# A change to a kernel

A Trainium2 kernel in raw Bass. Each change is traced through the code before it is run; then its result is given, and at the end why.

## The inputs

The reference program's inputs, by name, type and shape:

~~~text
x: float32 [4, 256, 48, 48]
L0_conv_w1: float32 [128, 256, 7, 7]
L0_conv_b1: float32 [128]
L0_conv_w2: float32 [49, 128, 1, 1]
L0_conv_b2: float32 [49]
L0_conv_bn_gamma: float32 [49]
L0_conv_bn_beta: float32 [49]
L0_conv_bn_mean: float32 [49]
L0_conv_bn_var: float32 [49]
L0_ffn_Wr: float32 [256, 8]
L0_ffn_br: float32 [8]
L0_ffn_W1: float32 [8, 256, 512]
L0_ffn_b1: float32 [8, 512]
L0_ffn_W2: float32 [8, 512, 256]
L0_ffn_b2: float32 [8, 256]
L0_ffn_gamma: float32 [256]
L0_ffn_beta: float32 [256]
~~~

## The kernel

This version passes the check below. Parts that the changes do not touch are left out, as marked.

~~~python
from contextlib import ExitStack
import concourse.bass as bass
from concourse import mybir
from concourse.bass import ds
ALU = mybir.AluOpType
ACT = mybir.ActivationFunctionType
F32 = mybir.dt.float32
F32R = mybir.dt.float32r
F16 = mybir.dt.float16
U32 = mybir.dt.uint32
AX = mybir.AxisListType
P = 128
B, C, HH, WW = 4, 256, 48, 48
KS = 7
ROWS = [3, 0, 1, 2, 4, 5, 6]
TAPS = KS * KS
SIDE = HH // 2
IMGS = B * 4
PIX = SIDE * SIDE
N = IMGS * PIX
SB = N // B
CC = C // P
CMID = 128
TR = 4
TT = TR * SIDE
NT = SIDE // TR
BI = IMGS // B
MO = 6
TILES = SIDE // MO
# ... lines 30 to 36 left out
OG = 16
# ... lines 38 to 40 left out
EPAD = 66
# ... lines 42 to 48 left out
    def __init__(self, eng, sem, run, per, first=0):
        self.eng, self.sem, self.base, self.n = eng, sem, run * per, first
# ... lines 51 to 63 left out
def is_first(q):
    return isinstance(q, int) and q == 0
# ... lines 66 to 70 left out
def later(b, m, by, per):
    if m + by < per:
        return b, m + by
    return None if isinstance(b, int) and b == B - 1 else (b + 1, m + by - per)
# ... lines 75 to 111 left out
def conv_phase(nc, xt, w1g, b1, w2, b2, bn_gamma, bn_beta, bn_mean, bn_var, ident_d, data_d, tap_d, xn_d, attn_d):
# ... lines 113 to 119 left out
    XBUFS = 3
    POOL_SET = 3
    BACK = [float(v) for v in toom_tables()[2]]
    with ExitStack() as ctx:
        def sb(name, shape, dt):
            return ctx.enter_context(nc.sbuf_tensor(name, shape, dt))
        def ps(name, shape):
            return ctx.enter_context(nc.psum_tensor(name, shape, F32))
        def sem(name):
            return ctx.enter_context(nc.semaphore(name))
# ... lines 130 to 135 left out
        ident = sb("ident", [P, P], F32)
# ... lines 137 to 140 left out
        ve = sb("ve", [TT, 2, NT], F32)
        nmean = sb("nmean1", [TT, 2, NT], F32)
        shift = sb("shift1", [TT, 2, NT], F32)
        rstd = sb("rstd", [TT, 2, NT], F32)
        mhalf = sb("mhalf", [TT, NT], F32)
# ... lines 146 to 185 left out
        rstd_step = sem("rstd_step1")
# ... lines 187 to 232 left out
        def _(sp):
            def load_x(n):
# ... lines 235 to 238 left out
                src = xt[n * PIX:(n + 1) * PIX, :].rearrange("(t p) c -> p t c", p=TT)
                sp.dma_start(xa[:, s], src).then_inc(x_loaded[s], 16)
            def store_xn(n):
                s = n % XBUFS
                sp.wait_ge(xn_ready, n + 1)
                dst = xn_d[n * PIX:(n + 1) * PIX, :].rearrange("(t p) c -> p t c", p=TT)
                sp.dma_start(dst, xa[:, s]).then_inc(xn_stored[s], 16)
            def store_attn(n):
                sp.wait_ge(alo_ready, 2 * (n + 1))
                sp.dma_start(attn_d[:, :, n * PIX:(n + 1) * PIX], aTs[:, n % 2]).then_inc(at_stored[n % 2], 16)
# ... lines 249 to 252 left out
            sp.dma_start(ident[:, :], ident_d).then_inc(id_loaded, 16)
# ... lines 254 to 265 left out
            for b in range(B):
                n, last = BI * (b + 1), BI * (b - 1)
# ... lines 268 to 276 left out
            for s in range(XBUFS):
                sp.wait_ge(xn_stored[s], 16 * len(range(s, IMGS, XBUFS)))
            for i in range(2):
                sp.wait_ge(at_stored[i], 16 * IMGS // 2)
        @block.gpsimd
        def _(pool):
            nc.gpsimd.memset(mhalf[:, :], -0.5).then_inc(set_up, 1)
# ... lines 284 to 286 left out
            def rsqrt(n):
# ... lines 288 to 290 left out
                nc.gpsimd.tensor_tensor(rstd[:, n % 2], ve[:, n % 2], mhalf[:, :], ALU.pow).then_inc(rstd_step, 1)
                pool.wait_ge(rstd_step, 2 * n + 1)
                nc.gpsimd.tensor_tensor(shift[:, n % 2], nmean[:, n % 2], rstd[:, n % 2],
                                        ALU.mult).then_inc(rstd_step, 1)
# ... lines 295 to 298 left out
            nc.gpsimd.tensor_tensor(bnp[:, 6:7], bnp[:, 5:6], mhalf[0:TAPS, 0:1], ALU.pow).then_inc(bn_rstd, 1)
# ... lines 300 to 302 left out
        def _(act):
            def normalise_x(n):
                act.wait_ge(rstd_step, 2 * (n + 1))
                for t in range(NT):
                    last = nc.scalar.activation(xa[:, n % XBUFS, t, :], xa[:, n % XBUFS, t, :], ACT.Identity,
                                                bias=shift[:, n % 2, t:t + 1], scale=rstd[:, n % 2, t:t + 1])
                last.then_inc(xn_ready, 1)
# ... lines 310 to 324 left out
            def copy_m(b, p):
# ... lines 326 to 330 left out
                nc.scalar.activation(msb[:, p % 2, :], pM[:, (NP * b + 2 * p) % 3, 0:BW], ACT.Copy,
                                     scale=BACK[2 * p]).then_inc(m_copied, 1)
            def relu(b, i):
                act.wait_ge(y_step, (b + 1) * Y_STEPS)
                k = ydata[:, i * PIX:(i + 1) * PIX]
                nc.scalar.activation(k, k, ACT.Relu, bias=b1s[:, 0:1], scale=back_w[:, 0:1]).then_inc(k1_ready, 1)
# ... lines 337 to 392 left out
        def _(dve):
# ... lines 394 to 416 left out
            def tap_scale(pair):
                if pair == 0:
                    dve.wait_ge(id_loaded, 16)
                for a in range(2):
                    dve.wait_ge(mag_ready, 2 * pair + a + 1)
                    nc.vector.tensor_scalar(dg[:, a, :], ident[0:OG * KS, 0:OG * KS], mags[:, 2 * pair + a:2 * pair + a + 1], None,
                                            ALU.mult).then_inc(mags_spread, 1)
# ... lines 424 to 472 left out
            def shift_logits(b, i):
                s = Steps(dve, sm_step, b, SM_STEPS, SHIFTED[i] - 3)
                L = l_bank(b, i)[0:TT, 0:NT * TAPS].rearrange("p (t k) -> p t k", t=NT)
# ... lines 476 to 484 left out
            def normalise(b, i):
                s = Steps(dve, sm_step, b, SM_STEPS, NORMED[i] - 4)
                dve.wait_ge(exp_ready, BI * b + i + 1)
                s.did(nc.vector.tensor_reduce(sm[:, i, :], Et[:, i], AX.X, ALU.add))
                s.settle()
                s.did(nc.vector.reciprocal(sm[:, i, :], sm[:, i, :]))
                s.settle()
                s.did(nc.vector.tensor_scalar(sm[:, i, :], sm[:, i, :], ATT_SCALE, None, ALU.mult))
                s.settle()
                s.did(tt(Et[:, i], Et[:, i], sm[:, i, :, None].broadcast_to([TT, NT, TAPS]), ALU.mult))
                s.at(NORMED[i])
# ... lines 496 to 559 left out
        def _(pe):
            def turn_v(m):
# ... lines 562 to 566 left out
                for r in range(2):
                    last = nc.tensor.matmul(v_in(m)[:, :, r * TR * TILES:(r + 1) * TR * TILES],
                                            xa[:, n % XBUFS, 2 * g + r, c * P:(c + 1) * P], Td[:, :],
                                            start=True, stop=True)
                last.then_inc(v_turned, 1)
            def turn_u(u):
# ... lines 573 to 577 left out
                for z in range(2):
                    piece = 2 * (u % U_PAIR) + z
                    c, row = piece // KS, ROWS[piece % KS]
                    for a in range(2):
                        last = nc.tensor.matmul(u_in(u)[:, z, :, a * OG:(a + 1) * OG],
                                                wst[2 * pair + a][:, row * C + c * P:row * C + (c + 1) * P],
                                                Gs[:, pair % 2, :], start=True, stop=True)
                last.then_inc(u_turned, 1)
# ... lines 586 to 596 left out
            def conv(b, k, c):
# ... lines 598 to 611 left out
                for piece in range(c * KS, (c + 1) * KS):
                    for hi_u, hi_v in ((0, 0), (0, 1), (1, 0)):
                        last = product(b, k, piece, hi_u, hi_v, piece == 0 and hi_u + hi_v == 0,
                                       piece == PIECES - 1 and hi_u == 1)
                if c == CC - 1:
                    last.then_inc(m_ready, 1)
            def logits(b, i):
# ... lines 619 to 623 left out
                L = l_bank(b, i)[0:TT, 0:NT * TAPS]
                nc.tensor.matmul(L, ones[0:1, 0:TT], brow[:, :, :].rearrange("p t k -> p (t k)"),
                                 start=True, stop=False)
                for t in range(NT):
                    at = i * PIX + t * TT
                    last = nc.tensor.matmul(L[:, t * TAPS:(t + 1) * TAPS], ydata[:, at:at + TT], w2T[:, :],
                                            start=False, stop=(t == NT - 1))
                last.then_inc(logits_ready, 1)
            def turn_a(b, i):
# ... lines 633 to 638 left out
                for h in range(2):
                    for t in range(3):
                        at = (3 * h + t) * TAPS
                        last = nc.tensor.transpose(a_bank(b, i, h)[0:EPAD, t * TT:(t + 1) * TT],
                                                   E[:, i, at:at + EPAD], ident[0:TT, 0:TT])
                    last.then_inc(aT_ready, 1)
# ... lines 645 to 649 left out
            for pair in range(PAIRS_OG):
# ... lines 651 to 656 left out
                if pair == 0:
                    pe.wait_ge(bn_step, BN_STEPS)
                    nc.tensor.transpose(pL[:, 0:TAPS], w2s[:, :], ident[0:TAPS, 0:TAPS]).then_inc(w2_turned, 1)
                    nc.tensor.transpose(pL[0:1, P:P + TAPS], bnp[:, 0:1], ident[0:TAPS, 0:TAPS]).then_inc(w2_turned, 1)
# ... lines 661 to 676 left out
BROWS = 5
TB = BROWS * SIDE
NB = -(-SIDE // BROWS)
TL = PIX - (NB - 1) * TB
# ... lines 681 to 686 left out
SBANKS, OBANKS = 3, 4
SPREAD_SLOTS = SIDE // SLOT
T_SUMS = (NB + 1) // 2
T_STEPS = T_SUMS + 2 * NB + 2
def window(d, h, w):
    return TB * d - SIDE * (h - R) - (w - R)
G0 = -min(window(d, h, SIDE - 1) for d, h in HHS)
GW = G0 + max(window(d, h, 0) for d, h in HHS) + TB
def spread_table():
    import numpy as np
    g = np.zeros((2, TAPS, len(EDGE) + 1, GW), np.float16)
    for v, w in enumerate([SIDE // 2] + EDGE):
        for ki in range(KS):
            for kj in range(KS):
# ... lines 701 to 707 stand in the diff
        def sem(name):
            return ctx.enter_context(nc.semaphore(name))
        G = sb("G", list(spread_d.shape), F16)
        aT = sb("aT", [2 * TAPS, N], F16)
        A = sb("A", [TB, BLK, 2, IMGS, NB, TB], F16)
        xr = sb("xr", [TB, 2, NB, C], F32)
        xn = sb("xn", [TB, 2, NB, C], F32)
        X = sb("X", [TB, XB, 2, NB, C], F16)
        ts_ = sb("ts", [TB, 2, NB, C], F32)
        tn = sb("tn", [TB, 2, NB, C], F32)
        acc = sb("acc", [TB, 2, NB, C], F32)
        ones = sb("ones2", [TB, 1], F32)
# ... lines 720 to 728 stand in the diff
        pC = ctx.enter_context(nc.psum_tensor("pC", [P, 512], F32))
        g_loaded = sem("g_loaded")
        c_loaded = sem("c_loaded")
# ... lines 732 to 743 left out
        t_step = sem("t_step")
        rstd_step = sem("rstd_step")
        tn_ready = sem("tn_ready")
# ... lines 747 to 754 stand in the diff
            return NB if (NB - 1) * BROWS + h < SIDE else NB - 1
        def rows_of(t):
            return TB if t < NB - 1 else TL
        def summed(n):
            return (BI - 1) * (n // BI) + max(n % BI, 1)
        def halves(dram, n, tile):
            at = n * PIX
            whole = dram[at:at + (NB - 1) * TB, :].rearrange("(t p) c -> p t c", p=TB)
            return (whole, tile[:, 0:NB - 1, :]), (dram[at + (NB - 1) * TB:at + PIX, :], tile[0:TL, NB - 1, :])
        block = ctx.enter_context(nc.Block())
        @block.sync
        def _(sp):
            def load_xn(n):
                if n >= 2:
                    sp.wait_ge(xlo_ready, n - 1)
                for src, dst in halves(xn_d, n, xn[:, n % 2]):
                    sp.dma_start(dst, src).then_inc(xn_loaded[n % 2], 16)
            def load_x(n):
                if n >= 2:
                    sp.wait_ge(t_step, (n - 2) * T_STEPS + T_SUMS)
                for src, dst in halves(xt, n, xr[:, n % 2]):
                    sp.dma_start(dst, src).then_inc(xr_loaded[n % 2], 16)
            for hl in range(2):
                sp.dma_start(aT[hl * TAPS:(hl + 1) * TAPS, :], attn_d[:, hl, :]).then_inc(at_loaded, 16)
# ... lines 779 to 781 left out
            for dst, src in const_loads:
                sp.dma_start(dst, src).then_inc(c_loaded, 16)
            for n in range(2, 4):
                load_xn(n)
            for n in range(2, IMGS):
# ... lines 787 to 796 stand in the diff
            nc.gpsimd.memset(ones[:, :], 1.0).then_inc(set_up, 1)
            for a in range(2):
                nc.gpsimd.memset(A[:, 0, a, :, :, R * SIDE:TB], 0.0).then_inc(a_zeroed, 1)
# ... lines 800 to 812 stand in the diff
                pool.wait_ge(tn_ready, n + 1)
                if n % BI == 1 and b >= 2:
                    pool.wait_ge(sums_ready, b - 1)
                a = acc[:, b % 2]
                first = tn[:, (n - 1) % 2] if n % BI == 1 else a
                nc.gpsimd.tensor_tensor(a, first, tn[:, n % 2], ALU.add).then_inc(acc_step, 1)
            for n in range(IMGS):
                scale(n)
                if n % BI != 1 and n > 0:
                    accumulate(n - 1)
            accumulate(IMGS - 1)
# ... lines 824 to 827 left out
        def spread_from(u):
            nb = blocks_of(ITEMS[u][1])
            return pS[0:TB, u % SBANKS, 0:SLOT * IMGS * nb].rearrange("p (w n t) -> p n t w", w=SLOT, t=nb)
        @block.scalar
        def _(act):
            act.dma_start(G[:, :, :], spread_d).then_inc(g_loaded, 16)
# ... lines 834 to 838 left out
                    act.wait_ge(o_ready, T_SUMS * (n - XB + 1))
                nc.scalar.copy(X[:, n % XB, 0], xn[:, n % 2]).then_inc(xhi_ready, 1)
            def store(n):
# ... lines 842 to 864 stand in the diff
                if u in (NU // 3, 2 * NU // 3):
                    x_high(u // (NU // 3) - 1)
            for n in range(IMGS):
                store(n)
# ... lines 869 to 875 stand in the diff
                nc.vector.memset(xn[96:TB, s, NB - 1, :], 0.0).then_inc(pads_set, 1)
            nc.vector.memset(mv[96:TB, NB - 1, :], 0.0).then_inc(pads_set, 1)
            for s in range(2):
                nc.vector.memset(tn[96:TB, s, NB - 1, :], 0.0).then_inc(pads_set, 1)
# ... lines 880 to 883 left out
            def sums(n):
                s = Steps(dve, t_step, n, T_STEPS)
                dve.wait_ge(xr_loaded[n % 2], 32 * (n // 2 + 1))
                if n >= 2:
                    dve.wait_ge(t_stored[n % 2], 32 * (n // 2))
                    dve.wait_ge(tn_ready, n - 1)
                for u in range(T_SUMS):
                    dve.wait_ge(o_ready, T_SUMS * n + u + 1)
                    rows, end = rows_of(2 * u), min(2 * u + 2, NB)
                    s.did(nc.vector.scalar_tensor_tensor(
                        ts_[0:rows, n % 2, 2 * u:end, :].rearrange("p t c -> p (t c)"),
                        pO[0:rows, (T_SUMS * n + u) % OBANKS, 0:(end - 2 * u) * C], 1.0 / ATT_SCALE,
                        xr[0:rows, n % 2, 2 * u:end, :].rearrange("p t c -> p (t c)"), ALU.mult, ALU.add))
                s.at(T_SUMS)
            def statistics(n):
                s = Steps(dve, t_step, n, T_STEPS, T_SUMS)
                s.settle()
                for t in range(NB):
                    rows = rows_of(t)
                    s.did(nc.vector.bn_stats(st[0:rows, t, :], ts_[0:rows, n % 2, t, :]))
                s.settle()
                for t in range(NB):
                    rows = rows_of(t)
                    s.did(nc.vector.bn_aggr(mv[0:rows, t, :], st[0:rows, t, :]))
                s.settle()
                after(dve, rstd_step, 2 * n)
# ... lines 910 to 915 stand in the diff
                if u in (NU // 3 + 2, 2 * NU // 3 + 2):
                    x_low((u - 2) // (NU // 3) - 1)
            dve.wait_ge(pads_set, 3)
            for n in range(IMGS):
                sums(n)
# ... lines 921 to 926 stand in the diff
            nc.vector.tensor_scalar(means, total, 1.0 / SB, None, ALU.mult).then_inc(mean_ready, 1)
            dve.wait_ge(mean_ready, 1)
        @block.tensor
        def _(pe):
            pe.wait_ge(g_loaded, 16)
            aTv = aT[:, :].rearrange("p (i x) -> p i x", i=IMGS)
            def spread_taps(u):
# ... lines 934 to 937 left out
                for w in range(k * SLOT, (k + 1) * SLOT):
                    at = window(d, h, w) + G0
                    v = 1 + EDGE.index(w) if w in EDGE else 0
                    o = (w % SLOT) * IMGS * nb
                    first = h * SIDE + w % MO * TILES + w // MO
                    last = nc.tensor.matmul(pS[0:TB, u % SBANKS, o:o + IMGS * nb], G[:, v, at:at + TB],
                                            aTv[:, :, first:first + (nb - 1) * TB + 1:TB], start=True, stop=True)
                last.then_inc(spread, 1)
            def attend(n):
                pe.wait_ge(xlo_ready, n + 1)
                for u in range(T_SUMS):
# ... lines 949 to 951 left out
                    for t in range(2 * u, min(2 * u + 2, NB)):
                        terms = [(d, a, x) for d in (-1, 0, 1) if 0 <= t + d < NB
                                 for a, x in ((0, 0), (0, 1), (1, 0))]
                        for k, (d, a, x) in enumerate(terms):
                            ki, ko = rows_of(t + d), rows_of(t)
                            last = nc.tensor.matmul(
                                pO[0:ko, (T_SUMS * n + u) % OBANKS, (t % 2) * C:(t % 2 + 1) * C],
# ... lines 959 to 965 stand in the diff
                    for t in range(NB):
                        last = nc.tensor.matmul(pC[:, at:at + 1], acc[:, b % 2, t, c * P:(c + 1) * P], ones[:, :],
                                                start=(t == 0), stop=(t == NB - 1))
                last.then_inc(sums_ready, 1)
            pe.wait_ge(at_loaded, 32)
            for u in range(NU):
# ... lines 972 to 981 stand in the diff
CAPACITY = float(-(-N * 5 // (4 * EXPERTS)))
CT = 3
CN = CT * P
# ... lines 985 to 993 stand in the diff
            return ctx.enter_context(nc.sbuf_tensor(name, shape, dt))
        def sem(name):
            return ctx.enter_context(nc.semaphore(name))
# ... lines 997 to 1009 left out
        w1l = sb("w1l", [P, TOPK, CC, FH], F32R)
        w2h = sb("w2h", [P, TOPK, FB, C], F32R)
# ... lines 1012 to 1018 stand in the diff
        xh = sb("xh", [P, 2, CC, CN], F32R)
        xl = sb("xl", [P, 2, CC, CN], F32R)
        gf = sb("gf", [P, 2, CN], F32)
        gh = sb("gh", [P, 2, JB, CN], F32R)
        gl = sb("gl", [P, 2, JB, CN], F32R)
        z = sb("z", [P, CT, C], F32)
        o = sb("o", [P, 2, CT, C], F32)
        spare = sb("spare3", [1, 1], F32)
        st = sb("st3", [P, CT, 6], F32)
        mv = sb("mv3", [P, CT, 2], F32)
# ... lines 1029 to 1034 stand in the diff
        c_set = sem("c_set")
        r_pe = sem("r_pe")
        r_step = sem("r_step")
# ... lines 1038 to 1041 left out
        w2_loaded = sem("w2_loaded")
        w1hi_ready = sem("w1hi_ready")
        w2hi_ready = sem("w2hi_ready")
# ... lines 1045 to 1052 stand in the diff
        h_ready = sem("h_ready")
        gelu_done = sem("gelu_done")
        g_step = sem("g_step")
        y_ready = sem("y_ready3")
        bias_added = sem("bias_added")
        z_step = sem("z_step")
        rstd_ready = sem("rstd_ready3")
        out_stored = [sem(f"out_stored{s}") for s in range(2)]
        block = ctx.enter_context(nc.Block())
# ... lines 1062 to 1074 stand in the diff
                sp.dma_start(out[ds(n * CN, CN), :].rearrange("(t p) c -> p t c", p=P),
                             o[:, s]).then_inc(out_stored[s], 16)
            def load_experts(b):
                if not is_first(b):
                    sp.wait_ge(row_loaded, 16 * (B - 1))
                    sp.wait_ge(w2_step, 2 * b)
                chosen = [sp.value_load(idx[0:1, k:k + 1] if is_first(b) else irow[0:1, ds(TOPK * b + k, 1)],
                                        min_val=0, max_val=EXPERTS - 1) for k in range(TOPK)]
                for k, e in enumerate(chosen):
                    sp.dma_start(w1r[:, k], ew1[ds(e, 1)].rearrange("e (c p) f -> p (e c) f", p=P)
                                 ).then_inc(w1_loaded[k], 16)
                for k, e in enumerate(chosen):
                    sp.dma_start(b1r[:, k], ew_b(eb1, e)).then_inc(b_loaded, 16)
                    sp.dma_start(b2r[:, k], eb2[ds(e, 1), :].broadcast_to([P, C])).then_inc(b_loaded, 16)
                for k, e in enumerate(chosen):
                    sp.dma_start(w2r[:, k], ew2[ds(e, 1)].rearrange("e (f p) c -> p (e f) c", p=P)
# ... lines 1091 to 1107 stand in the diff
            batch_loop(sp, body)
            for s in range(2):
                sp.wait_ge(out_stored[s], 16 * B * CHUNKS // 2)
        @block.gpsimd
        def _(pool):
            nc.gpsimd.memset(ones[:, :], 1.0).then_inc(c_set, 1)
            nc.gpsimd.memset(mhalf[:, :], -0.5).then_inc(c_set, 1)
            pool.wait_ge(c_set, 2)
            def add_bias(b, m):
# ... lines 1117 to 1129 stand in the diff
                pool.wait_ge(z_step, n * Z_ALL + Z_VE)
                nc.gpsimd.tensor_tensor(rstd[:, :], ve[:, :], mhalf[:, :], ALU.pow).then_inc(rstd_ready, 1)
            add_bias(0, 0)
            def body(b):
                for m in range(CHUNKS):
                    if later(b, m, 1, CHUNKS):
                        add_bias(*later(b, m, 1, CHUNKS))
# ... lines 1137 to 1139 left out
        def _(act):
# ... lines 1141 to 1146 left out
            def split_w1(b):
                if not is_first(b):
# ... lines 1149 to 1152 left out
            def split_w2(b):
                act.wait_ge(w2_loaded, 32 * (b + 1))
                if not is_first(b):
                    act.wait_ge(y_ready, CT * CHUNKS * b)
                for k in range(TOPK):
                    nc.scalar.activation(w2h[:, k], w2r[:, k], ACT.Copy,
                                         scale=wbc[:, ds(TOPK * b + k, 1)]).then_inc(w2hi_ready, 1)
            def take_x(b, m):
                n, s = CHUNKS * b + m, m % 2
                act.wait_ge(x_turned, 2 * (n + 1))
                if not (is_first(b) and m < 2):
                    act.wait_ge(h_ready, JB * (n - 1))
                nc.scalar.copy(xh[:, s], pT[:, :, 0:CN]).then_inc(xh_ready, 1)
            def gelus(b, m):
                n, s = CHUNKS * b + m, m % 2
                if not (is_first(b) and m < 2):
                    act.wait_ge(y_ready, CT * (n - 1))
                for j in range(JB):
                    act.wait_ge(h_ready, JB * n + j + 1)
                    if not (is_first(b) and m == 0 and j < 2):
                        act.wait_ge(g_step, JB * n + j - 1)
                    for dst in (gf[:, j % 2, :], gh[:, s, j, :]):
# ... lines 1175 to 1180 stand in the diff
            gelus(0, 0)
# ... lines 1182 to 1187 stand in the diff
                        split_w2(b)
                    if later(b, m, 1, CHUNKS):
# ... lines 1190 to 1195 stand in the diff
                        split_w1(b + 1)
            batch_loop(act, body)
        @block.vector
        def _(dve):
# ... lines 1200 to 1204 left out
            def softmax_shift(src, dst, col):
                do(nc.vector.tensor_reduce(rc[:, col:col + 1], src, AX.X, ALU.max))
                do(nc.vector.tensor_scalar(dst, src, rc[:, col:col + 1], None, ALU.subtract))
            def softmax_divide(src, dst, col):
                do(nc.vector.tensor_reduce(rc[:, col:col + 1], src, AX.X, ALU.add))
                do(nc.vector.reciprocal(rc[:, col:col + 1], rc[:, col:col + 1]))
                do(nc.vector.tensor_scalar(dst, src, rc[:, col:col + 1], None, ALU.mult))
# ... lines 1212 to 1216 left out
            do(nc.vector.tensor_scalar(r[:, 5, :], pT[0:B, 0, 64:64 + EXPERTS], float(SB), None, ALU.mult))
            do(nc.vector.reciprocal(r[:, 5, :], r[:, 5, :]))
            do(nc.vector.tensor_scalar(r[:, 5, :], r[:, 5, :], CAPACITY, 1.0, ALU.mult, ALU.min))
            do(tt(r[:, 6, :], r[:, 5, :], r[:, 4, :], ALU.mult))
# ... lines 1221 to 1236 left out
            def split_w1(b):
# ... lines 1238 to 1242 left out
                if not is_first(b):
                    dve.wait_ge(bias_added, 2 * CHUNKS * b)
# ... lines 1245 to 1251 left out
            def split_w2(b):
                for k in range(TOPK):
                    dve.wait_ge(w2hi_ready, 2 * b + k + 1)
                    stt(w2l[:, k], w2r[:, k], wbc[:, ds(TOPK * b + k, 1)], w2h[:, k].bitcast(F32),
                        ALU.mult, ALU.subtract).then_inc(w2_step, 1)
            def take_x(b, m):
                n, sl = CHUNKS * b + m, m % 2
                dve.wait_ge(xh_ready, n + 1)
                tt(xl[:, sl], pT[:, :, 0:CN], xh[:, sl].bitcast(F32), ALU.subtract).then_inc(xl_ready, 1)
# ... lines 1261 to 1266 left out
            def sum_up(b, m):
# ... lines 1268 to 1270 left out
                dve.wait_ge(bias_added, 2 * (n + 1))
                def add(t):
                    dve.wait_ge(y_ready, CT * n + t + 1)
# ... lines 1274 to 1308 left out
            def body(b):
                for m in range(CHUNKS):
                    if m == 0 and not is_first(b):
                        split_w2(b)
                    if later(b, m, 1, CHUNKS):
                        split_hidden(*later(b, m, 1, CHUNKS), range(half))
                    if m > 0:
                        finish(b, m - 1)
                    elif not is_first(b):
                        finish(b - 1, CHUNKS - 1)
                    if later(b, m, 1, CHUNKS):
                        split_hidden(*later(b, m, 1, CHUNKS), range(half, JB))
                    if later(b, m, 2, CHUNKS):
                        take_x(*later(b, m, 2, CHUNKS))
                    if m == CHUNKS - 2 and later(b, m, 2, CHUNKS):
# ... lines 1324 to 1328 left out
        def _(pe):
            pe.wait_ge(c_set, 2)
            for c in range(CC):
                nc.tensor.matmul(pT[0:B, 1, 0:EXPERTS], mean[:, c * B:(c + 1) * B], wrs[:, c, :],
# ... lines 1333 to 1339 left out
            nc.tensor.matmul(pT[:, 1, 64:64 + TOPK * B], ones[0:B, :],
                             wdiag[:, :, :].rearrange("p b k -> p (b k)"),
                             start=True, stop=True).then_inc(r_pe, 1)
# ... lines 1343 to 1349 stand in the diff
                        last = nc.tensor.transpose(pT[:, c, t * P:(t + 1) * P],
                                                   tnk[:, s, t, c * P:(c + 1) * P], ident[:, :])
                    last.then_inc(x_turned, 1)
            def layer1(b, m):
                n, s = CHUNKS * b + m, m % 2
                pe.wait_ge(xl_ready, n + 1)
                for j in range(JB):
                    if m == 0 and j % FB == 0:
                        pe.wait_ge(w1_step, TOPK * b + j // FB + 1)
                    if not (is_first(b) and m == 0 and j < 4):
# ... lines 1360 to 1362 left out
                    for i, (c, w, x) in enumerate(terms):
                        last = nc.tensor.matmul(pH[:, j % 4, 0:CN], w[:, k, c, f * P:(f + 1) * P], x[:, s, c, :],
                                                start=(i == 0), stop=(i == len(terms) - 1))
                    last.then_inc(h_ready, 1)
            def layer2(b, m):
# ... lines 1368 to 1371 left out
                for t in range(CT):
                    if not (is_first(b) and m == 0 and t < 2):
                        pe.wait_ge(z_step, (n - 1) * Z_ALL + 2 * t + 2 if t < 2 else n * Z_ALL + 1)
                    terms = [(j, g, w) for j in range(JB) for g, w in ((gh, w2h), (gh, w2l), (gl, w2h))]
                    for i, (j, g, w) in enumerate(terms):
                        last = nc.tensor.matmul(pY[:, (CT * m + t) % 2, 0:C], g[:, s, j, t * P:(t + 1) * P],
                                                w[:, j // FB, j % FB, :],
                                                start=(i == 0), stop=(i == len(terms) - 1))
                    last.then_inc(y_ready, 1)
# ... lines 1381 to 1383 left out
            def body(b):
                for m in range(CHUNKS):
                    if later(b, m, 1, CHUNKS):
                        layer1(*later(b, m, 1, CHUNKS))
                    if later(b, m, 2, CHUNKS):
                        turn_x(*later(b, m, 2, CHUNKS))
                    layer2(b, m)
            batch_loop(pe, body)
def program(nc, xt, w1g, b1, w2, b2, bn_gamma, bn_beta, bn_mean, bn_var, wr, br, ew1, eb1, ew2, eb2,
            gamma, beta, ident_d, spread_d, data_d, tap_d, out):
# ... lines 1394 to 1400 stand in the diff
            return ctx.enter_context(nc.sbuf_tensor(name, shape, F32))
        mean = sb("mean", [P, CC * B])
        consts = ident, wrs, brs, gam, bet = (sb("ident3", [P, P]), sb("wrs", [P, CC, EXPERTS]),
                                              sb("brs", [1, EXPERTS]), sb("gam", [P, C]), sb("bet", [P, C]))
# ... lines 1405 to 1412 stand in the diff
    from concourse.bass_utils import run_bass_kernel_spmd
    a = {k: np.asarray(v) for k, v in inputs.items()}
# ... lines 1415 to 1417 left out
    arrays = {
        "xt": parity_order(a["x"]).reshape(N, C),
# ... lines 1420 to 1429 left out
        "ew1": a["L0_ffn_W1"],
        "eb1": a["L0_ffn_b1"].reshape(EXPERTS, FB, P).transpose(0, 2, 1),
        "ew2": a["L0_ffn_W2"],
        "eb2": a["L0_ffn_b2"],
        "gamma": a["L0_ffn_gamma"].reshape(1, C),
        "beta": a["L0_ffn_beta"].reshape(1, C),
        "ident": np.eye(P, dtype=np.float32),
# ... lines 1437 to 1442 left out
    args = [nc.dram_tensor(f"in_{k}", v.shape, mybir.dt.from_np(v.dtype), kind="ExternalInput").ap()
# ... lines 1444 to 1449 left out
~~~

## The check

Each version is built for the chip and then run in the instruction-level simulator with its race detector on. The run must end, and the outputs must be finite and agree with the reference within bounds. A version can fail by a data race, a semaphore race, a deadlock, NaN or inf, wrong values, a read of memory that it has not written, or a refusal by the build. The simulator fills memory that was never written with NaN and refuses most reads of bytes that still belong to an earlier tile.

## Change 1, to the kernel above

~~~diff
--- before.py
+++ after.py
@@ -701,7 +701,7 @@
                 if 0 <= w + kj - R < SIDE:
                     g[:, ki * KS + kj, v, SIDE * ki + kj + G0] = 1
     return g.reshape(2 * TAPS, len(EDGE) + 1, GW)
-def attend_phase(nc, xt, xn_d, attn_d, spread_d, t_d, tn_d, mean, const_loads):
+def attend_phase(nc, xt, xn_d, attn_d, spread_d, t_d, stat_d, mean, ident, const_loads):
     with ExitStack() as ctx:
         def sb(name, shape, dt):
             return ctx.enter_context(nc.sbuf_tensor(name, shape, dt))
@@ -720,9 +720,9 @@
         st = sb("st2", [TB, NB, 6], F32)
         mv = sb("mv2", [TB, NB, 2], F32)
         ve = sb("ve2", [TB, NB], F32)
-        rstd = sb("rstd2", [TB, 2, NB], F32)
+        rs = sb("rs", [TB, B, NB, 2, BI], F32)
+        sT = sb("sT", [NB * 2 * BI, 2, TB], F32)
         nmean = sb("nmean", [TB, NB], F32)
-        shift = sb("shift", [TB, 2, NB], F32)
         mhalf = sb("mhalf2", [TB, NB], F32)
         pS = ctx.enter_context(nc.psum_tensor("pS", [P, SBANKS, 512], F32))
         pO = ctx.enter_context(nc.psum_tensor("pO", [P, OBANKS, 512], F32))
@@ -747,8 +747,10 @@
         acc_step = sem("acc_step")
         sums_ready = sem("sums_ready")
         mean_ready = sem("mean_ready")
+        stats_turned = sem("stats_turned")
+        stats_taken = sem("stats_taken")
+        stats_stored = [sem(f"stats_stored{s}") for s in range(2)]
         t_stored = [sem(f"t_stored{s}") for s in range(2)]
-        tn_stored = [sem(f"tn_stored{s}") for s in range(2)]
         ITEMS = [(d, h, k) for d, h in HHS for k in range(SPREAD_SLOTS)]
         NU = len(ITEMS)
         def blocks_of(h):
@@ -787,10 +789,9 @@
                 load_x(n)
                 if n + 2 < IMGS:
                     load_xn(n + 2)
-            sp.wait_ge(c_loaded, 16 * len(const_loads))
             for s in range(2):
+                sp.wait_ge(stats_stored[s], 32 * B // 2)
                 sp.wait_ge(t_stored[s], 16 * 2 * IMGS // 2)
-                sp.wait_ge(tn_stored[s], 16 * 2 * IMGS // 2)
         @block.gpsimd
         def _(pool):
             nc.gpsimd.memset(mhalf[:, :], -0.5).then_inc(set_up, 1)
@@ -800,13 +801,11 @@
                 nc.gpsimd.memset(A[:, 2, a, :, :, 0:(BROWS - R) * SIDE], 0.0).then_inc(a_zeroed, 1)
             pool.wait_ge(set_up, 2)
             def scale(n):
-                if n >= 2:
-                    pool.wait_ge(tn_ready, n - 1)
+                rstd, shift = rs[:, n // BI, :, 0, n % BI], rs[:, n // BI, :, 1, n % BI]
                 pool.wait_ge(t_step, (n + 1) * T_STEPS)
-                nc.gpsimd.tensor_tensor(rstd[:, n % 2], ve[:, :], mhalf[:, :], ALU.pow).then_inc(rstd_step, 1)
+                nc.gpsimd.tensor_tensor(rstd, ve[:, :], mhalf[:, :], ALU.pow).then_inc(rstd_step, 1)
                 pool.wait_ge(rstd_step, 2 * n + 1)
-                nc.gpsimd.tensor_tensor(shift[:, n % 2], nmean[:, :], rstd[:, n % 2],
-                                        ALU.mult).then_inc(rstd_step, 1)
+                nc.gpsimd.tensor_tensor(shift, nmean[:, :], rstd, ALU.mult).then_inc(rstd_step, 1)
             def accumulate(n):
                 b = n // BI
                 after(pool, acc_step, summed(n) - 1)
@@ -842,23 +841,24 @@
                 act.wait_ge(t_step, n * T_STEPS + T_SUMS)
                 for dst, src in halves(t_d, n, ts_[:, n % 2]):
                     act.dma_start(dst, src).then_inc(t_stored[n % 2], 16)
-            def store_tn(n):
-                act.wait_ge(tn_ready, n + 1)
-                for dst, src in halves(tn_d, n, tn[:, n % 2]):
-                    act.dma_start(dst, src).then_inc(tn_stored[n % 2], 16)
             def normalise(n):
                 act.wait_ge(rstd_step, 2 * (n + 1))
                 if n >= 2:
                     act.wait_ge(acc_step, summed(n - 2))
-                    act.wait_ge(tn_stored[n % 2], 32 * (n // 2))
                 else:
                     act.wait_ge(pads_set, 4 + n)
                 for t in range(NB):
                     rows = rows_of(t)
+                    scale, bias = (rs[0:rows, n // BI, t, w, n % BI:n % BI + 1] for w in range(2))
                     last = nc.scalar.activation(tn[0:rows, n % 2, t, :], ts_[0:rows, n % 2, t, :], ACT.Identity,
-                                                bias=shift[0:rows, n % 2, t:t + 1],
-                                                scale=rstd[0:rows, n % 2, t:t + 1])
+                                                bias=bias, scale=scale)
                 last.then_inc(tn_ready, 1)
+            def store_stats(b):
+                act.wait_ge(stats_taken, b + 1)
+                rows = stat_d[2 * b:2 * b + 2, :].rearrange("w (i x) -> (w i) x", i=BI)
+                act.dma_start(rows[:, 0:(NB - 1) * TB].rearrange("q (t p) -> t q p", p=TB),
+                              sT[0:(NB - 1) * 2 * BI, b % 2, :]).then_inc(stats_stored[b % 2], 16)
+                act.dma_start(rows[:, (NB - 1) * TB:], sT[(NB - 1) * 2 * BI:, b % 2, 0:TL]).then_inc(stats_stored[b % 2], 16)
             for u in range(NU):
                 act.wait_ge(spread, u + 1)
                 nc.scalar.copy(spread_to(0, u), spread_from(u)).then_inc(ahi_spread, 1)
@@ -869,7 +869,9 @@
                 if n + 2 < IMGS:
                     x_high(n + 2)
                 normalise(n)
-                store_tn(n)
+                if n % BI == BI - 1 and n > BI:
+                    store_stats(n // BI - 1)
+            store_stats(B - 1)
         @block.vector
         def _(dve):
             for s in range(2):
@@ -910,6 +912,11 @@
                 s.did(nc.vector.tensor_scalar(ve[:, :], mv[:, :, 1], 1e-5, None, ALU.add))
                 s.did(nc.vector.tensor_scalar(nmean[:, :], mv[:, :, 0], -1.0, None, ALU.mult))
                 s.at(T_STEPS)
+            def take_stats(b):
+                dve.wait_ge(stats_turned, b + 1)
+                if b >= 2:
+                    dve.wait_ge(stats_stored[b % 2], 32 * (b // 2))
+                nc.vector.tensor_copy(sT[:, b % 2, :], pC[0:NB * 2 * BI, P:P + TB]).then_inc(stats_taken, 1)
             for u in range(NU):
                 dve.wait_ge(ahi_spread, u + 1)
                 nc.vector.tensor_tensor(spread_to(1, u), spread_from(u), spread_to(0, u), ALU.subtract).then_inc(alo_spread, 1)
@@ -921,6 +928,9 @@
                 statistics(n)
                 if n + 2 < IMGS:
                     x_low(n + 2)
+                if n % BI == BI - 1 and n > BI:
+                    take_stats(n // BI - 1)
+            take_stats(B - 1)
             dve.wait_ge(sums_ready, B)
             total = pC[:, 0:CC * B].rearrange("p (c e) -> p c e", c=CC)
             means = mean[:, :].rearrange("p (c e) -> p c e", c=CC)
@@ -959,7 +969,12 @@
                                 A[0:ki, d + 1, a, n, t, 0:ko], X[0:ki, n % XB, x, t + d, :],
                                 start=(k == 0), stop=(k == len(terms) - 1))
                     last.then_inc(o_ready, 1)
+            def turn_stats(b):
+                pe.wait_ge(rstd_step, 2 * BI * (b + 1))
+                nc.tensor.transpose(pC[0:NB * 2 * BI, P:P + TB], rs[:, b].rearrange("p t w i -> p (t w i)"),
+                                    ident[0:TB, 0:TB]).then_inc(stats_turned, 1)
             def sum_tokens(b):
+                pe.wait_ge(stats_taken, b + 1)
                 pe.wait_ge(acc_step, (BI - 1) * (b + 1))
                 for c in range(CC):
                     at = c * B + b
@@ -972,10 +987,15 @@
                 spread_taps(u)
             pe.wait_ge(a_zeroed, 4)
             pe.wait_ge(alo_spread, NU)
+            pe.wait_ge(c_loaded, 16 * len(const_loads))
             for n in range(IMGS):
                 attend(n)
                 if n > BI and n % BI == 2:
-                    sum_tokens(n // BI - 1)
+                    turn_stats(n // BI - 1)
+                if n > BI + 2 and n % BI == 1:
+                    sum_tokens(n // BI - 2)
+            sum_tokens(B - 2)
+            turn_stats(B - 1)
             sum_tokens(B - 1)
 EXPERTS, TOPK, FH = 8, 2, 512
 FB = FH // P
@@ -985,9 +1005,11 @@
 CHUNKS = SB // CN
 JB = TOPK * FB
 R_STEPS = 21
+TBUFS = CHUNKS
+AHEAD = 4
 Z_VE = 3 * CT + 1
 Z_ALL = 5 * CT + 1
-def ffn_phase(nc, mean, consts, t_d, tn_d, ew1, eb1, ew2, eb2, out):
+def ffn_phase(nc, mean, consts, t_d, stat_d, ew1, eb1, ew2, eb2, out):
     ident, wrs, brs, gam, bet = consts
     with ExitStack() as ctx:
         def sb(name, shape, dt):
@@ -1012,7 +1034,7 @@
         w2l = sb("w2l", [P, TOPK, FB, C], F32R)
         b1c = sb("b1c", [P, TOPK, FB], F32)
         b2c = sb("b2c", [P, 2, C], F32)
-        tk = sb("tk", [P, 2, CT, C], F32)
+        tk = sb("tk", [P, TBUFS, CT, C], F32)
         tnk = sb("tnk", [P, 2, CT, C], F32)
         tb = sb("tb", [P, 2, CT, C], F32)
         tnb = sb("tnb", [P, 2, CT, C], F32)
@@ -1029,6 +1051,7 @@
         ve = sb("ve3", [P, CT], F32)
         rstd = sb("rstd3", [P, CT], F32)
         mhalf = sb("mhalf3", [P, CT], F32)
+        xs = sb("xs", [P, TBUFS, 2, CT], F32)
         pT = ctx.enter_context(nc.psum_tensor("pT", [P, CC, 512], F32))
         pH = ctx.enter_context(nc.psum_tensor("pH", [P, 4, 512], F32))
         pY = ctx.enter_context(nc.psum_tensor("pY", [P, 2, 512], F32))
@@ -1045,8 +1068,8 @@
         w1_step = sem("w1_step")
         w2_step = sem("w2_step")
         bias_step = sem("bias_step")
-        tk_loaded = [sem(f"tk_loaded{s}") for s in range(2)]
-        tnk_loaded = [sem(f"tnk_loaded{s}") for s in range(2)]
+        tk_loaded = [sem(f"tk_loaded{s}") for s in range(TBUFS)]
+        tn_made = sem("tn_made")
         x_turned = sem("x_turned")
         xh_ready = sem("xh_ready")
         xl_ready = sem("xl_ready")
@@ -1062,13 +1085,15 @@
         @block.sync
         def _(sp):
             def load_chunk(b, m):
-                n, s = CHUNKS * b + m, m % 2
-                if not (is_first(b) and m < 2):
-                    sp.wait_ge(x_turned, 2 * (n - 1))
-                    sp.wait_ge(bias_added, 2 * (n - 1))
+                n, s = CHUNKS * b + m, m % TBUFS
+                if not is_first(b):
+                    sp.wait_ge(tn_made, 2 * (n - TBUFS + 1))
+                    sp.wait_ge(bias_added, 2 * (n - TBUFS + 1))
                 rows = ds(n * CN, CN)
-                sp.dma_start(tnk[:, s], tn_d[rows, :].rearrange("(t p) c -> p t c", p=P)).then_inc(tnk_loaded[s], 16)
                 sp.dma_start(tk[:, s], t_d[rows, :].rearrange("(t p) c -> p t c", p=P)).then_inc(tk_loaded[s], 16)
+                for w in range(2):
+                    sp.dma_start(xs[:, s, w], stat_d[ds(2 * b + w, 1), m * CN:(m + 1) * CN].rearrange(
+                        "o (t p) -> p (o t)", p=P), allow_slow_non_contiguous=True).then_inc(tk_loaded[s], 16)
             def store_chunk(b, m):
                 n, s = CHUNKS * b + m, m % 2
                 sp.wait_ge(z_step, (n + 1) * Z_ALL)
@@ -1091,17 +1116,16 @@
                                  ).then_inc(w2_loaded, 16)
             def ew_b(eb1, e):
                 return eb1[ds(e, 1)].rearrange("e p f -> (e p) f")
-            load_chunk(0, 0)
-            load_chunk(0, 1)
+            for m in range(AHEAD):
+                load_chunk(0, m)
             sp.wait_ge(r_step, 16)
             load_experts(0)
             for b in range(1, B):
                 sp.dma_start(irow[0:1, TOPK * b:TOPK * (b + 1)], idx[b:b + 1, 0:TOPK]).then_inc(row_loaded, 16)
-            load_chunk(0, 2)
             def body(b):
                 for m in range(CHUNKS):
-                    if later(b, m, 3, CHUNKS):
-                        load_chunk(*later(b, m, 3, CHUNKS))
+                    if later(b, m, AHEAD, CHUNKS):
+                        load_chunk(*later(b, m, AHEAD, CHUNKS))
                     if m == 1 and later(b, m, CHUNKS, CHUNKS):
                         load_experts(b + 1)
                     store_chunk(b, m)
@@ -1117,13 +1141,13 @@
                 n, s = CHUNKS * b + m, m % 2
                 if m == 0:
                     pool.wait_ge(bias_step, 3 * (b + 1))
-                pool.wait_ge(tnk_loaded[s], 16 * (CHUNKS // 2 * b + m // 2 + 1))
-                pool.wait_ge(tk_loaded[s], 16 * (CHUNKS // 2 * b + m // 2 + 1))
+                pool.wait_ge(tn_made, 2 * (n + 1))
+                pool.wait_ge(tk_loaded[m % TBUFS], 48 * (CHUNKS // TBUFS * b + m // TBUFS + 1))
                 if not (is_first(b) and m < 2):
                     pool.wait_ge(z_step, (n - 1) * Z_ALL)
                 nc.gpsimd.tensor_tensor(tnb[:, s], tnk[:, s], b2c[:, 1:2, :].broadcast_to([P, CT, C]),
                                         ALU.add).then_inc(bias_added, 1)
-                nc.gpsimd.tensor_tensor(tb[:, s], tk[:, s], bet[:, None, :].broadcast_to([P, CT, C]),
+                nc.gpsimd.tensor_tensor(tb[:, s], tk[:, m % TBUFS], bet[:, None, :].broadcast_to([P, CT, C]),
                                         ALU.add).then_inc(bias_added, 1)
             def rsqrt(b, m):
                 n = CHUNKS * b + m
@@ -1175,6 +1199,18 @@
                         last = nc.scalar.activation(dst, pH[:, j % 4, 0:CN], ACT.Gelu,
                                                     bias=b1c[:, j // FB, j % FB:j % FB + 1])
                     last.then_inc(gelu_done, 1)
+            def normalise(b, m):
+                n, s = CHUNKS * b + m, m % 2
+                act.wait_ge(tk_loaded[m % TBUFS], 48 * (CHUNKS // TBUFS * b + m // TBUFS + 1))
+                if not (is_first(b) and m < 2):
+                    act.wait_ge(x_turned, 2 * (n - 1))
+                    act.wait_ge(bias_added, 2 * (n - 1))
+                for t in range(CT):
+                    last = nc.scalar.activation(tnk[:, s, t, :], tk[:, m % TBUFS, t, :], ACT.Identity,
+                                                bias=xs[:, m % TBUFS, 1, t:t + 1], scale=xs[:, m % TBUFS, 0, t:t + 1])
+                last.then_inc(tn_made, 2)
+            normalise(0, 0)
+            normalise(0, 1)
             take_x(0, 0)
             split_w1(0)
             act.wait_ge(bias_step, 3)
@@ -1182,6 +1218,7 @@
             take_x(0, 1)
             act.wait_ge(r_step, R_STEPS + 1)
             split_w2(0)
+            normalise(0, 2)
             def body(b):
                 for m in range(CHUNKS):
                     if m == 0 and not is_first(b):
@@ -1190,6 +1227,8 @@
                         if m == CHUNKS - 1:
                             act.wait_ge(bias_step, 3 * (b + 2))
                         gelus(*later(b, m, 1, CHUNKS))
+                    if later(b, m, 3, CHUNKS):
+                        normalise(*later(b, m, 3, CHUNKS))
                     if later(b, m, 2, CHUNKS):
                         take_x(*later(b, m, 2, CHUNKS))
                     if m == CHUNKS - 2 and later(b, m, 2, CHUNKS):
@@ -1343,7 +1382,7 @@
             pe.wait_ge(r_step, R_STEPS + 1)
             def turn_x(b, m):
                 n, s = CHUNKS * b + m, m % 2
-                pe.wait_ge(tnk_loaded[s], 16 * (CHUNKS // 2 * b + m // 2 + 1))
+                pe.wait_ge(tn_made, 2 * (n + 1))
                 after(pe, xl_ready, n)
                 for c in range(CC):
                     for t in range(CT):
@@ -1394,7 +1433,7 @@
     xn_d = nc.dram_tensor("xn_scratch", (N, C), F32, kind="Internal").ap()
     attn_d = nc.dram_tensor("attn_scratch", (TAPS, 2, N), F16, kind="Internal").ap()
     t_d = nc.dram_tensor("t_scratch", (N, C), F32, kind="Internal").ap()
-    tn_d = nc.dram_tensor("tn_scratch", (N, C), F32, kind="Internal").ap()
+    stat_d = nc.dram_tensor("stat_scratch", (2 * B, SB), F32, kind="Internal").ap()
     conv_phase(nc, xt, w1g, b1, w2, b2, bn_gamma, bn_beta, bn_mean, bn_var, ident_d, data_d, tap_d, xn_d, attn_d)
     with ExitStack() as ctx:
         def sb(name, shape):
@@ -1405,8 +1444,8 @@
         const_loads = [(ident[:, :], ident_d), (wrs[:, :, :], wr.rearrange("(c p) e -> p c e", p=P)),
                        (brs[:, :], br), (gam[:, :], gamma.broadcast_to([P, C])),
                        (bet[:, :], beta.broadcast_to([P, C]))]
-        attend_phase(nc, xt, xn_d, attn_d, spread_d, t_d, tn_d, mean, const_loads)
-        ffn_phase(nc, mean, consts, t_d, tn_d, ew1, eb1, ew2, eb2, out)
+        attend_phase(nc, xt, xn_d, attn_d, spread_d, t_d, stat_d, mean, ident, const_loads)
+        ffn_phase(nc, mean, consts, t_d, stat_d, ew1, eb1, ew2, eb2, out)
 def kernel(**inputs):
     import numpy as np
     import concourse.bacc as bacc
~~~

### Trace

1. Hunks in order.
   - `attend_phase` takes `stat_d` and `ident` in place of `tn_d`.
   - `rstd2` and `shift` are replaced by `rs` [120,4,5,2,4], and `sT` [40,2,120] is new.
   - Semaphores `stats_turned`, `stats_taken` and `stats_stored` are added, and `tn_stored` is removed.
   - The SP tail loses `c_loaded` and waits on `stats_stored`.
   - `scale` writes `rs` and drops its `tn_ready` wait.
   - ACT drops `store_tn`, reads `rs` and adds `store_stats`.
   - DVE adds `take_stats`, reading `pC` columns 128:248.
   - PE adds `turn_stats` and moves `sum_tokens`.
   - In the FFN, `tk` grows to 6 slots and `xs` is new. `tnk` is now made by ACT `normalise` and counted on `tn_made`, chunks are loaded 4 ahead, and the waits in `add_bias` and `turn_x` change.
   - `program` declares `stat_d` (8, 2304).

2. Constants: BI=4, NB=5, TB=120, TL=96, T_SUMS=3, T_STEPS=15, SB=2304, CN=384, CHUNKS=6, CT=3.

3. Is `rs` complete before the transpose? `scale(n)` writes `rs[:, n // BI, :, 0, n % BI]` and plane 1, each [120,5] with every row. `ve` rows 96:120 of block 4 come from the `mv` memset, so they are finite. `turn_stats(b)` waits for `rstd_step` at `2 * BI * (b + 1)`: 8 for b=0, which is `scale(3)`; 32 for b=3, which is `scale(15)`. All 40 columns are written by then.

4. The `tn_ready` wait left `scale`. It protected a two-slot `rstd`/`shift`. `rs` has a distinct cell per n, so no cell is reused. `ve` and `nmean` are still protected by `after(dve, rstd_step, 2 * n)`. The second Pool op still waits for `2 * n + 1`.

5. Removed `tn_stored` wait: its DMA reader is gone. The remaining reader of `tn` is `accumulate`, covered by `acc_step` at `summed(n - 2)`. `ts_` reuse still waits for `tn_ready` and `t_stored`.

6. The `pC` bank. PE order: n=6 T0, n=9 S0, n=10 T1, n=13 S1, n=14 T2, then S2, T3, S3. DVE reads after `stats_turned >= b + 1`. The next PE write to the bank is S(b), which waits for `stats_taken >= b + 1`. Both S(b) and T(b+1) are on PE. Can a read meet a write in this bank? No: each T is followed by an S that waits for the read, and the final DVE read waits for `sums_ready` 4. A `start=True` clears bits and keeps data (the Trainium skill, PSUM page), and each five-matmul column group is unbroken, so the sums survive.

7. Deadlock in attend.
   - `take_stats(0)` runs in DVE trip 7, after `x_low(9)`. T0 is already queued after `attend(6)` and needs only `scale(3)`.
   - S0 after `attend(9)` needs that copy and `acc_step` 3.
   - Pool `accumulate(9)`, after `scale(10)`, needs `sums_ready` 1, that is S0, which needs nothing from Pool beyond `accumulate(3)`.
   - `accumulate(13)` needs `sums_ready` 2, S1 after `attend(13)`. S1 needs `take_stats(1)` from DVE trip 11 and `acc_step` 6.
   - S2 needs `take_stats(2)`, after `statistics(15)`, which waits for `rstd_step` 30, `scale(14)`. Pool reaches it before `accumulate(13)`.
   - T3 needs `scale(15)`, behind `accumulate(13)`, whose S1 is done.
   - ACT `store_stats(0)` in trip 7 follows `x_high(9)`, which DVE needs first. No cycle.

8. `sT` slots. `take_stats(2)` waits for `stats_stored[0]` at 32, both DMAs of `store_stats(0)`. The pair for b=2 is issued only after `stats_taken` 3. `take_stats(3)` does the same on slot 1. The SP tail waits for 64 per slot, 2 stores × 32.

9. Layout. The `sT` row is t*8 + w*4 + i. The destination `t q p`, with q = w*4+i, has shape [4,8,120] against a source of [32,120]: equal counts, 3840, and the same order. The tail [8,96] goes to columns 480:576. Does the builder accept unequal ranks? The printed lines and the Trainium skill do not say, so this remains a risk without a verdict.

10. `ident` in attend is read after PE waits for `c_loaded` at 80, five loads. That wait also replaces the one removed from SP, since PE must pass it before its stream ends.

11. Operands: the fp32 transpose takes [120,40] to [40,120] with a 120×120 identity. The DVE copy takes fp32 PSUM to SBUF. Pool touches only SBUF. The generator unpacks plane 0 as `scale` and plane 1 as `bias`, matching what Pool wrote.

12. Attend space, per partition. `A` is 115200 with three blocks, `aT` 18432, and five 10240-byte buffers make 51200. `G` is 7×383×2 = 5362, taking six edge columns and the rows the window implies. `X` is 15360 if XB=3; four slots would already have exceeded the space before. Outer tensors are 2688. `rs` is 640, `sT` 960, and the other small ones 224. The sum is 210066, below the limit of about 208 KiB. XB and EDGE are unseen, but growth is only 1520 bytes.

13. FFN space: `tk` adds 12288 and `xs` 144. The large tensors come to about 164 KB, well inside.

14. FFN slots. `load_chunk` for n≥6 waits for `tn_made` and `bias_added` at 2(n-5), exactly chunk n-6, covering the readers of both `tk` and `xs`. `tk_loaded[s]` gains 48 per batch, and readers wait for 48(b+1). The next loads come only after both readers passed, so no other increment can fill a wait.

15. `tnk` slots. `normalise(n)` waits for `x_turned` and `bias_added` at 2(n-1), chunk n-2 read by PE and Pool. PE and Pool wait for `tn_made` at 2(n+1). The single increment of 2 per chunk agrees. The Trainium skill describes compute semaphores as stepping by 1; nothing printed shows a refusal of 2, so a small risk stays.

16. FFN deadlock. The ACT prologue `normalise(0, 2)` needs `x_turned` 2 and `bias_added` 2, `add_bias(0, 0)`, which needs `bias_step` 3 and chunk 0. Trip n: ACT does `gelus(n+1)`, then `normalise(n+3)`, needing `add_bias(n+1)`, which needs `finish(n-1)` complete. DVE does that between halves of `split_hidden(n+1)`, whose gelus are already before it on ACT. PE `turn_x(n+2)` needs `normalise(n+2)`, from ACT trip n-1. SP loads chunk n+3 in trip n-1 before `store_chunk(n-1)`. The chain always points backwards. At the last batch `later` returns None once `m + by` passes the last chunk.

17. Values: `xs[p,s,w,t]` is stat row 2b+w, column m*384+t*128+p, the token of `tk[p,s,t]`. ACT applies the same scale and bias to the same stored `t`, so `tnk` matches the former `tn`.

18. Weighing: no ordering, count or layout fault is found. The riskiest new access is the `pC` read beside the sums, closed by `pe.wait_ge(stats_taken, b + 1)`. What remains is builder acceptance of the unequal DMA shapes, the slow-DMA flag and the increment of 2. The forecast is that the version passes.

Verdict before the run: it passes the check (chance of passing: 82 in 100).

### Result

The version passed the check.

## Why change 1 passed

A near version failed with a semaphore race:

~~~text
SemaphoreRace: DVE (I-5917) waits for semaphore $172 stats_stored >= 32, which can be met by Activation (I-5279) (incremented it to 16), Activation (I-5280) (incremented it to 32) and also by Activation (I-5334) (incremented it to 48), Activation (I-5335) (incremented it to 64): on hardware the wait may pass after either.
~~~

From that version to this one:

~~~diff
--- before.py
+++ after.py
@@ -750,5 +750,5 @@
         stats_turned = sem("stats_turned")
         stats_taken = sem("stats_taken")
-        stats_stored = sem("stats_stored")
+        stats_stored = [sem(f"stats_stored{s}") for s in range(2)]
         t_stored = [sem(f"t_stored{s}") for s in range(2)]
         ITEMS = [(d, h, k) for d, h in HHS for k in range(SPREAD_SLOTS)]
@@ -790,6 +790,6 @@
                 if n + 2 < IMGS:
                     load_xn(n + 2)
-            sp.wait_ge(stats_stored, 32 * B)
             for s in range(2):
+                sp.wait_ge(stats_stored[s], 32 * B // 2)
                 sp.wait_ge(t_stored[s], 16 * 2 * IMGS // 2)
         @block.gpsimd
@@ -858,6 +858,6 @@
                 rows = stat_d[2 * b:2 * b + 2, :].rearrange("w (i x) -> (w i) x", i=BI)
                 act.dma_start(rows[:, 0:(NB - 1) * TB].rearrange("q (t p) -> t q p", p=TB),
-                              sT[0:(NB - 1) * 2 * BI, b % 2, :]).then_inc(stats_stored, 16)
-                act.dma_start(rows[:, (NB - 1) * TB:], sT[(NB - 1) * 2 * BI:, b % 2, 0:TL]).then_inc(stats_stored, 16)
+                              sT[0:(NB - 1) * 2 * BI, b % 2, :]).then_inc(stats_stored[b % 2], 16)
+                act.dma_start(rows[:, (NB - 1) * TB:], sT[(NB - 1) * 2 * BI:, b % 2, 0:TL]).then_inc(stats_stored[b % 2], 16)
             for u in range(NU):
                 act.wait_ge(spread, u + 1)
@@ -916,5 +916,5 @@
                 dve.wait_ge(stats_turned, b + 1)
                 if b >= 2:
-                    dve.wait_ge(stats_stored, 32 * (b - 1))
+                    dve.wait_ge(stats_stored[b % 2], 32 * (b // 2))
                 nc.vector.tensor_copy(sT[:, b % 2, :], pC[0:NB * 2 * BI, P:P + TB]).then_inc(stats_taken, 1)
             for u in range(NU):
~~~

The weakest place is the reuse of `sT[:, b % 2, :]`. `take_stats(2)` overwrites slot 0, and by then the two DMAs of `store_stats(1)`, which read slot 1, have been issued too. The near version counted both slots on one semaphore and waited for `32 * (b - 1)`, 32 at b=2. `store_stats(0)` raises it to 16 and 32, and `store_stats(1)` to 48 and 64. Those are the four Activation increments in the message: nothing orders the second pair behind the DVE wait or behind the first pair's increments, so the count does not show that slot 0 was read out.

Here `then_inc(stats_stored[b % 2], 16)` and `dve.wait_ge(stats_stored[b % 2], 32 * (b // 2))` keep one count per slot. At b=2 only the pair of `store_stats(0)` can reach 32 on slot 0. The next pair on it belongs to `store_stats(2)`, held by `act.wait_ge(stats_taken, b + 1)` until the copy behind this wait is done. Slot 1 works alike at b=3.

The deciding rule, one semaphore per slot in flight, comes from the Trainium skill's page on DMA. The message shows the checker refusing a wait that an unordered increment can meet. The `pC` bank is kept safe separately by `pe.wait_ge(stats_taken, b + 1)`.

The trace in hindsight. The forecast was right. Step 8 closed the risk that the near version fell to, though the last step named the `pC` read as riskiest. A false statement: step 7, S0 "needs nothing from Pool beyond `accumulate(3)`". S0 waits for `stats_taken` 1, set in DVE trip 7 after `statistics(7)`, which waits for `rstd_step` 14, so at least `scale(6)`. Pool still reaches that before `accumulate(9)`, and the conclusion holds. Step 12 rested on unseen XB and EDGE, step 16 partly on left-out `finish` lines. The pass settles the build doubts: the unequal DMA shapes of step 9, the space of step 12, the increment of 2 in step 15 and the slow-DMA flag. It settles nothing about the chip.

To carry over. When a change adds DMA stores from alternating buffer slots, list every increment that can be in flight when the slot's reuse wait is met. If another slot's DMA can feed that count, as with one semaphore for both slots, and its increment is not one of those that the wait counts and is ordered neither after the wait nor after the increments that the wait counts, the wait does not prove that this slot is free.
